# A change to a kernel

A Trainium2 kernel in raw Bass. Each change is traced through the code before it is run; then its result is given, and at the end why.

## The inputs

From the reference program:

~~~python
kernel_name = 'mk_prb_d4_jaxref_r8_773fc1'
~~~

The reference program's inputs, by name, type and shape:

~~~text
L0_attn_x: float32 [8, 256, 128]
L0_attn_Wq: float32 [128, 128]
L0_attn_Wk: float32 [128, 128]
L0_attn_Wv: float32 [128, 128]
L0_attn_Wo: float32 [128, 128]
L0_attn_bo: float32 [128]
L0_attn_Wf: float32 [8, 64]
L0_attn_bf: float32 [64]
L0_ffn_router_gate: float32 [128, 8]
L0_ffn_gate_w: float32 [8, 128, 512]
L0_ffn_up_w: float32 [8, 128, 512]
L0_ffn_down_w: float32 [8, 512, 128]
L1_attn_w_kv_down: float32 [128, 128]
L1_attn_w_kv_up: float32 [128, 2048]
L1_attn_w_q: float32 [128, 1024]
L1_attn_w_out: float32 [1024, 128]
L1_ffn_wg: float32 [128, 8]
L1_ffn_W1: float32 [8, 128, 512]
L1_ffn_b1: float32 [8, 512]
L1_ffn_W2: float32 [8, 512, 128]
L1_ffn_b2: float32 [8, 128]
L2_attn_Wq: float32 [128, 128]
L2_attn_bq: float32 [128]
L2_attn_Wk: float32 [128, 128]
L2_attn_bk: float32 [128]
L2_ffn_router_w: float32 [8, 128]
L2_ffn_w1: float32 [8, 128, 512]
L2_ffn_b1: float32 [8, 512]
L2_ffn_w2: float32 [8, 512, 128]
L2_ffn_b2: float32 [8, 128]
L3_attn_gain: float32 []
L3_attn_w_q: float32 [128, 128]
L3_attn_w_k: float32 [128, 128]
L3_attn_w_v: float32 [128, 128]
L3_attn_w_o: float32 [128, 128]
L3_ffn_W_r: float32 [128, 128]
L3_ffn_W_k: float32 [128, 128]
L3_ffn_W_v: float32 [128, 128]
L3_ffn_mu_r: float32 [128]
L3_ffn_mu_k: float32 [128]
~~~

## The kernel

This version passes the check below. Parts that the changes do not touch are left out, as marked.

~~~python
from contextlib import ExitStack, contextmanager
import numpy as np
import concourse.bass as bass
from concourse import mybir
ALU = mybir.AluOpType
ACT = mybir.ActivationFunctionType
AX = mybir.AxisListType
F32 = mybir.dt.float32
BF16 = mybir.dt.bfloat16
I32 = mybir.dt.int32
P = 128
BATCHES = 8
SEQ = 256
D = 128
TOKENS = BATCHES * SEQ
TILES = TOKENS // P
HEADS = 16
# ... lines 18 to 26 left out
HS = 64
LAG = 2
# ... lines 29 to 38 left out
    B.used_semaphores = list(handles.values())
# ... lines 40 to 47 left out
def setup(nc, I, B):
    with phase(nc, B, "setup", "x_in w_in zeroed rows_zero made ints wf_ready feat_psum feat_sbuf wt_psum wt_sbuf const") as (block, s):
        @block.sync
        def _(sp):
# ... lines 52 to 54 left out
            for half in range(2):
                sp.dma_start(B.bf_col[half * FEAT:(half + 1) * FEAT, :], columns(I["L0_attn_bf"])).then_inc(s["w_in"], 16)
# ... lines 57 to 63 left out
            for h in range(HEADS):
# ... lines 65 to 68 left out
        def _(pool):
            nc.gpsimd.memset(B.zeros[:, :], 0.0).then_inc(s["zeroed"], 1)
            nc.gpsimd.memset(B.wf_diag[:, :], 0.0).then_inc(s["zeroed"], 1)
            nc.gpsimd.memset(B.ident[:, :], 0.0).then_inc(s["made"], 1)
            nc.gpsimd.memset(B.ones[:, :], 1.0).then_inc(s["made"], 1)
            nc.gpsimd.memset(B.ident_b[:, :], 0.0).then_inc(s["made"], 1)
            nc.gpsimd.memset(B.causal_b[:, :], 0.0).then_inc(s["made"], 1)
            pool.wait_ge(s["made"], 4)
            for m in (B.ident, B.ident_b):
                nc.gpsimd.affine_select(out=m[:, :], in_=m[:, :], compare_op=ALU.not_equal, fill=1.0, base=0,
                                        pattern=[[-1, P]], channel_multiplier=1).then_inc(s["made"], 1)
            nc.gpsimd.affine_select(out=B.causal_b[:, :], in_=B.causal_b[:, :], compare_op=ALU.is_ge, fill=NEG, base=0,
                                    pattern=[[-1, P]], channel_multiplier=1).then_inc(s["made"], 1)
            v = B.same_head[:, :].rearrange("p (h j) -> p h j", j=8)
            ones = B.ones[:, :].rearrange("p (h j) -> p h j", j=8)
            nc.gpsimd.affine_select(out=v, in_=ones, compare_op=ALU.is_ge, fill=0.0, base=0,
                                    pattern=[[-8, HEADS], [0, 8]], channel_multiplier=1).then_inc(s["made"], 1)
            pool.wait_ge(s["made"], 8)
            nc.gpsimd.affine_select(out=v, in_=v, compare_op=ALU.is_ge, fill=0.0, base=7,
                                    pattern=[[8, HEADS], [0, 8]], channel_multiplier=-1).then_inc(s["made"], 1)
            pool.wait_ge(s["made"], 9)
            nc.gpsimd.tensor_copy(B.head_mask[:, :], v[:, :, 0]).then_inc(s["made"], 1)
            nc.gpsimd.iota(B.expert_m8[:, :, :], pattern=[[0, TILES], [1, EXPERTS]], base=-EXPERTS, channel_multiplier=0,
                           allow_small_or_imprecise_dtypes=True).then_inc(s["ints"], 1)
            nc.gpsimd.iota(B.int_a[:, :], pattern=[[1, P]], base=P, channel_multiplier=-1).then_inc(s["ints"], 1)
            nc.gpsimd.iota(B.int_b[:, :], pattern=[[0, 1]], base=0, channel_multiplier=1).then_inc(s["ints"], 1)
# ... lines 95 to 101 stand in the diff
            nc.gpsimd.affine_select(out=B.low_expert[:, :], in_=B.same_expert[:, :], compare_op=ALU.is_gt, fill=0.0,
                                    base=0, pattern=[[1, P]], channel_multiplier=-1).then_inc(s["ints"], 1)
        @block.vector
        def _(dve):
            dve.wait_ge(s["ints"], 3 + GATE_BITS)
            nc.vector.tensor_scalar(B.int_a[:, :], B.int_a[:, :], 7, None, ALU.bitwise_and).then_inc(s["const"], 1)
            nc.vector.tensor_scalar(B.int_b[:, :], B.int_b[:, :], 7, None, ALU.bitwise_and).then_inc(s["const"], 1)
            dve.wait_ge(s["const"], 2)
            nc.vector.tensor_scalar(B.same_expert[:, :], B.int_a[:, :], 0.0, None, ALU.is_equal).then_inc(s["const"], 1)
            nc.vector.tensor_copy(B.own_expert[:, :], B.int_b[:, :]).then_inc(s["const"], 1)
            nc.vector.tensor_copy(B.gate_bits_f[:, :], B.gate_bits[:, :]).then_inc(s["const"], 1)
            dve.wait_ge(s["made"], 9)
            nc.vector.tensor_scalar(B.not_same_head[:, :], B.same_head[:, :], -1.0, -NEG, ALU.add, ALU.mult).then_inc(s["const"], 1)
            for n in range(4):
                dve.wait_ge(s["feat_psum"], n + 1)
                w, half = (B.wqf, B.wkf)[n // 2], n % 2
                nc.vector.tensor_copy(w[:, half * 512:half * 512 + 512], B.ps[:, n % 2, :]).then_inc(s["feat_sbuf"], 1)
        @block.scalar
        def _(act):
            act.wait_ge(s["zeroed"], 1)
            for rows, cap, parts in ((B.rows0, CAP0, 4), (B.rows1, CAP1, 2), (B.rows2, CAP2, 2)):
                n = EXPERTS * cap * D // P // parts
                flat = rows.rearrange("r d -> (r d)").rearrange("(p a) -> p a", p=P)
# ... lines 125 to 127 left out
            nc.scalar.activation(B.wqt[:, :, :], B.ps[:, 2, 0:256].rearrange("p (a b) -> p a b", a=2),
                                 ACT.Copy).then_inc(s["wt_sbuf"], 1)
            act.wait_ge(s["rows_zero"], 16 * 8)
        @block.tensor
        def _(pe):
            pe.wait_ge(s["w_in"], 16 * 11)
            pe.wait_ge(s["made"], 5)
            for n, w in enumerate((B.wq0, B.wk0)):
                nc.tensor.transpose(B.ps[:, 2, n * P:(n + 1) * P], w[:, :], B.ident[:, :]).then_inc(s["wt_psum"], 1)
            pe.wait_ge(s["wt_sbuf"], 1)
            pe.wait_ge(s["wf_ready"], 16 * HEADS)
# ... lines 139 to 143 left out
def norm_and_route(nc, B, layer, cap):
    ps_t, ps_log, ps_te, ps_col = B.ps[:, 0:2, :], B.ps[:, 2, 0:P], B.ps[:, 3, 0:P], B.ps[:, 4, :]
    ps_te2 = B.ps[:, 5, 0:P]
    with phase(nc, B, f"route{layer}", "link centred squared var rstd xn xt_psum xt logits shifted exp onehot te_psum counted "
# ... lines 148 to 150 left out
        def _(act):
            def transposed(g):
                act.wait_ge(s["xt_psum"], g + 1)
                nc.scalar.activation(B.xn_t[:, g * 512:(g + 1) * 512], ps_t[:, g % 2, :], ACT.Copy).then_inc(s["xt"], 1)
# ... lines 155 to 163 left out
            if layer < 3:
                act.wait_ge(s["shifted"], 1)
                nc.scalar.activation(B.r_exp[:, :, :], B.r_a[:, :, :], ACT.Exp).then_inc(s["exp"], 1)
# ... lines 167 to 173 left out
        def _(pe):
# ... lines 175 to 193 left out
            nc.tensor.transpose(ps_te, B.r_choice[:, :, :].rearrange("p t e -> p (t e)"), B.ident[:, :]).then_inc(s["te_psum"], 1)
# ... lines 195 to 207 left out
            nc.tensor.transpose(ps_te2, B.te_slot[:, :], B.ident[:, :]).then_inc(s["slots_tok"], 1)
        @block.vector
        def _(dve):
# ... lines 211 to 217 left out
            def centre(g):
# ... lines 219 to 221 left out
                nc.vector.tensor_tensor(B.xn[:, t, :], B.x_res[:, t, :], per_tile(B.mean[:, t], D), ALU.add).then_inc(s["centred"], 1)
            def spread(g):
# ... lines 224 to 227 left out
                nc.vector.tensor_scalar(B.variance[:, t], B.variance[:, t], 1.0 / D, LN_EPS, ALU.mult, ALU.add).then_inc(s["var"], 1)
            def scale(g):
                t = group(g)
                dve.wait_ge(s["rstd"], g + 1)
                nc.vector.tensor_tensor(B.xn[:, t, :], B.xn[:, t, :], per_tile(B.rstd[:, t], D), ALU.mult).then_inc(s["xn"], 1)
# ... lines 233 to 257 left out
            if layer == 0:
# ... lines 259 to 273 left out
                with dve.Fori(0, GATE_BITS) as n:
                    bit = bass.ds(n, 1)
                    nc.vector.tensor_tensor(B.thr_try[:, :], B.thr[:, :], B.gate_bits[:, bit], ALU.bitwise_or).then_inc(s["link"], 1)
                    dve.wait_ge(s["link"], base + 3 * n + 1)
                    nc.vector.tensor_scalar(junk[:, :], te[:, :], B.thr_try[:, :].bitcast(F32), None, ALU.is_ge, ALU.add,
                                            accum_out=B.c_count[:, :]).then_inc(s["loop_cnt"], 1)
# ... lines 280 to 283 left out
                    nc.vector.tensor_tensor(B.thr[:, :], B.thr[:, :], B.thr_add[:, :], ALU.bitwise_or).then_inc(s["link"], 1)
# ... lines 285 to 287 left out
                nc.vector.tensor_scalar(keep[:, :], te[:, :], thr, None, ALU.is_gt, ALU.add,
                                        accum_out=B.c_above[:, :]).then_inc(s["counted"], 1)
# ... lines 290 to 292 left out
                nc.vector.tensor_reduce(B.c_ties[:, :], B.te_tie[:, :], AX.X, ALU.add).then_inc(s["counted"], 1)
# ... lines 294 to 306 left out
            nc.vector.tensor_reduce(B.c_kept[:, :], keep[:, :], AX.X, ALU.add).then_inc(s["counted"], 1)
# ... lines 308 to 332 left out
def linear_attention(nc, I, B):
    names = ("link scattered x_staged q_psum q_sbuf k_psum k_bias k_relu v_psum v_sbuf kv_psum kv_sbuf num_psum num_sbuf "
             "t_psum t_sbuf o_psum added w_next")
    ps = B.ps
    with phase(nc, B, "linear", names) as (block, s):
# ... lines 338 to 341 left out
        def _(act):
            with act.Fori(0, BATCHES) as b:
                act.wait_ge(s["v_psum"], b)
                act.nop()
                nc.scalar.activation(B.x_b[:, 0:SEQ], B.xn_t[:, bass.ds(b * SEQ, SEQ)], ACT.Copy).then_inc(s["x_staged"], 1)
                for j in range(4):
                    act.wait_ge(s["q_psum"], 4 * b + j + 1)
                    nc.scalar.activation(B.qf[:, 2 * j:2 * j + 2, :].rearrange("p a b -> p (a b)"), ps[:, j % 2, :], ACT.Relu,
                                         bias=B.bf_col[:, :]).then_inc(s["q_sbuf"], 1)
# ... lines 351 to 355 left out
                nc.scalar.activation(B.o_t[:, :, :].rearrange("p a b -> p (a b)"), ps[:, 7, 0:256], ACT.Copy).then_inc(s["t_sbuf"], 1)
        @block.tensor
        def _(pe):
            with pe.Fori(0, BATCHES) as b:
                pe.wait_ge(s["x_staged"], b + 1)
# ... lines 361 to 375 left out
                last.then_inc(s["v_psum"], 1)
# ... lines 377 to 392 left out
                for t in range(2):
                    last = nc.tensor.transpose(ps[:, 7, t * P:(t + 1) * P], B.o_nat[:, t, :], B.ident[:, :])
# ... lines 395 to 399 left out
                last.then_inc(s["o_psum"], 1)
        @block.vector
        def _(dve):
            with dve.Fori(0, BATCHES) as b:
                for j in range(4):
                    dve.wait_ge(s["k_psum"], 4 * b + j + 1)
                    nc.vector.tensor_tensor(B.kf[:, j // 2, (j % 2) * 512:(j % 2) * 512 + 512].rearrange("p (h f) -> p h f", f=FEAT),
                                            ps[:, 2 + j % 2, :].rearrange("p (h f) -> p h f", f=FEAT),
                                            B.bf_row[:, :].unsqueeze(1).to_broadcast([P, 8, FEAT]), ALU.add).then_inc(s["k_bias"], 1)
                dve.wait_ge(s["v_psum"], b + 1)
# ... lines 410 to 416 left out
                nc.vector.tensor_scalar(B.den[:, :], num[:, :, 8], 1e-6, None, ALU.max).then_inc(s["link"], 1)
                dve.wait_ge(s["link"], 2 * b + 1)
                nc.vector.reciprocal(B.den[:, :], B.den[:, :]).then_inc(s["link"], 1)
                dve.wait_ge(s["link"], 2 * b + 2)
                nc.vector.tensor_tensor(B.o_nat[:, :, :].rearrange("p t (h d) -> p (t h) d", d=8), num[:, :, 0:8],
                                        per_tile(B.den[:, :], 8), ALU.mult).then_inc(s["num_sbuf"], 1)
                dve.wait_ge(s["o_psum"], b + 1)
                xb = B.x_res[:, bass.ds(2 * b, 2), :]
                nc.vector.tensor_tensor(xb, xb, ps[:, 7, 256:512].rearrange("p (t d) -> p t d", d=D), ALU.add).then_inc(s["added"], 1)
        @block.sync
        def _(sp):
            for dst, src in ((B.w_kv_down[:, :], I["L1_attn_w_kv_down"]), (B.w_q[:, :], I["L1_attn_w_q"]),
                             (B.w_kv_up[:, :], I["L1_attn_w_kv_up"]), (B.w_out[:, :, :], I["L1_attn_w_out"].rearrange("(c p) d -> p c d", p=P))):
                sp.dma_start(dst, src).then_inc(s["w_next"], 16)
            sp.wait_ge(s["w_next"], 16 * 4)
def latent_attention(nc, I, B):
# ... lines 433 to 439 stand in the diff
            return (g % 2) * 2 + hh
        @block.sync
        def _(sp):
            loads = [(B.wq2[:, :], I["L2_attn_Wq"]), (B.wk2[:, :], I["L2_attn_Wk"]), (B.bq2[:, :], columns(I["L2_attn_bq"])),
                     (B.bk2[:, :], columns(I["L2_attn_bk"])), (B.bk2_row[:, :], row_on_all(I["L2_attn_bk"])),
                     (B.gain[:, :], row_on_all(I["L3_attn_gain"]))]
            loads += [(B.w3[:, n, :], w) for n, w in enumerate((I["L3_attn_w_q"], I["L3_attn_w_k"], I["L3_attn_w_v"], I["L3_attn_w_o"],
                                                                I["L3_ffn_W_r"], I["L3_ffn_W_k"], I["L3_ffn_W_v"]))]
            loads += [(B.mu[:, 0:1], columns(I["L3_ffn_mu_r"])), (B.mu[:, 1:2], columns(I["L3_ffn_mu_k"]))]
            for dst, src in loads:
                sp.dma_start(dst, src).then_inc(s["w_next"], 16)
            sp.wait_ge(s["w_next"], 16 * len(loads))
        @block.gpsimd
        def _(pool):
            scatter_rows(nc, pool, B, B.rows1, 1, EXPERTS * CAP1, s["scattered"])
        @block.tensor
        def _(pe):
            def projection(b, piece, parts):
                if piece >= 4:
                    pe.wait_ge(s["proj_a"], PIECES_A * b + piece - 3)
                bank = piece % 4
                for lo, hi, w, x in parts:
                    last = nc.tensor.matmul(ps[:, bank, lo:hi], w, x, start=True, stop=True)
                last.then_inc(s["proj_psum"], 1)
            def scores(b, g):
                n = G * b + g
# ... lines 466 to 483 stand in the diff
                                                   B.ident[:, :])
                last.then_inc(s["p_psum"], 1)
            def values(b, g):
# ... lines 487 to 506 stand in the diff
                    projection(b, 1 + c, [(i * SEQ, (i + 1) * SEQ, B.w_q[:, (2 * c + i) * P:(2 * c + i + 1) * P], x)
                                          for i in range(2)])
                pe.wait_ge(s["proj_a"], PIECES_A * b + 1)
# ... lines 510 to 606 stand in the diff
    SCALE = float(D) ** -0.5
    names = "link scattered x_staged proj_psum qk_sbuf v_sbuf wide s_psum maxed exped p_psum p_sbuf y_psum y_norm added scaled"
    with phase(nc, B, "small", names) as (block, s):
        def score_bank(g, hh):
            return (g % 2) * 2 + hh
        @block.gpsimd
        def _(pool):
            scatter_rows(nc, pool, B, B.rows2, 1, EXPERTS * CAP2, s["scattered"])
        @block.tensor
        def _(pe):
            def scores(b, g):
                n = G * b + g
                if g >= 2:
                    pe.wait_ge(s["exped"], n - 1)
                pe.wait_ge(s["wide"], n + 1)
                for hh in range(2):
                    for q in range(2):
                        last = nc.tensor.matmul(ps[:, score_bank(g, hh), q * SEQ:(q + 1) * SEQ],
                                                B.q_wide[:, 2 * g + hh, q * P:(q + 1) * P], B.k2_t[:, :], start=True, stop=True)
                last.then_inc(s["s_psum"], 1)
            def transposes(b, g):
                n = G * b + g
                pe.wait_ge(s["exped"], n + 1)
                pe.wait_ge(s["p_sbuf"], n)
                for hh in range(2):
                    for j in range(4):
                        last = nc.tensor.transpose(ps[:, 4 + hh, j * P:(j + 1) * P], B.p_nat[:, g % 2, hh, j * P:(j + 1) * P],
                                                   B.ident[:, :])
                last.then_inc(s["p_psum"], 1)
            def values(b, g):
                n = G * b + g
                pe.wait_ge(s["p_sbuf"], n + 1)
                if g >= 2:
                    pe.wait_ge(s["y_norm"], n - 1)
                for q in range(2):
                    for hh in range(2):
                        lo = 18 * q + 9 * hh
                        for k in range(2):
                            last = nc.tensor.matmul(ps[:, 6 + g % 2, lo:lo + 9], B.p_t[:, g % 2, hh, (2 * q + k) * P:(2 * q + k + 1) * P],
                                                    B.va0[:, k, 2 * g + hh, :], start=k == 0, stop=k == 1)
                last.then_inc(s["y_psum"], 1)
            with pe.Fori(0, BATCHES) as b:
                pe.wait_ge(s["x_staged"], b + 1)
                pe.wait_ge(s["y_norm"], G * b)
                for n, w in enumerate((B.wq2, B.wk2)):
                    nc.tensor.matmul(ps[:, 7, n * SEQ:(n + 1) * SEQ], w[:, :], B.x_b[:, 0:SEQ], start=True, stop=True)\
                        .then_inc(s["proj_psum"], 1)
                pe.wait_ge(s["exped"], G * b)
# ... lines 655 to 657 left out
                last.then_inc(s["proj_psum"], 1)
# ... lines 659 to 668 left out
        def _(act):
            act.wait_ge(s["scaled"], 1)
            with act.Fori(0, BATCHES) as b:
                act.wait_ge(s["proj_psum"], 3 * b)
                act.nop()
                nc.scalar.activation(B.x_b[:, 0:SEQ], B.xn_t[:, bass.ds(b * SEQ, SEQ)], ACT.Copy).then_inc(s["x_staged"], 1)
                act.wait_ge(s["proj_psum"], 3 * b + 2)
                nc.scalar.activation(B.q2_t[:, :], ps[:, 7, 0:SEQ], ACT.Identity, bias=B.bq2_scaled[:, :], scale=SCALE).then_inc(s["qk_sbuf"], 1)
                nc.scalar.activation(B.k2_t[:, :], ps[:, 7, SEQ:2 * SEQ], ACT.Identity, bias=B.bk2[:, :]).then_inc(s["qk_sbuf"], 1)
# ... lines 678 to 684 left out
                for g in range(G):
                    n = G * b + g
                    act.wait_ge(s["maxed"], n + 1)
                    if g >= 2:
                        act.wait_ge(s["p_psum"], n - 1)
                    for hh in range(2):
                        for q in range(2):
                            last = nc.scalar.activation(B.p_nat[:, g % 2, hh, q * SEQ:(q + 1) * SEQ],
                                                        ps[:, score_bank(g, hh), q * SEQ:(q + 1) * SEQ], ACT.Exp,
                                                        bias=B.neg_max2[:, g % 2, 2 * hh + q:2 * hh + q + 1])
                    last.then_inc(s["exped"], 1)
# ... lines 696 to 698 left out
        def _(dve):
            nc.vector.tensor_scalar(B.bq2_scaled[:, :], B.bq2[:, :], SCALE, None, ALU.mult).then_inc(s["scaled"], 1)
            with dve.Fori(0, BATCHES) as b:
                dve.wait_ge(s["proj_psum"], 3 * b + 3)
# ... lines 703 to 705 left out
                for g in range(G + LAG + 1):
                    if g < G:
                        n = G * b + g
                        dve.wait_ge(s["s_psum"], n + 1)
                        bank = ps[:, score_bank(g, 0):score_bank(g, 0) + 2, :].rearrange("p a (q k) -> p (a q) k", k=SEQ)
                        nc.vector.tensor_reduce(B.neg_max2[:, g % 2, :], bank, AX.X, ALU.max, negate=True).then_inc(s["maxed"], 1)
                    if LAG <= g < G + LAG:
                        n = G * b + g - LAG
                        dve.wait_ge(s["p_psum"], n + 1)
                        if g - LAG >= 2:
                            dve.wait_ge(s["y_psum"], n - 1)
                        nc.vector.tensor_copy(B.p_t[:, (g - LAG) % 2, :, :], ps[:, 4:6, :]).then_inc(s["p_sbuf"], 1)
                    if g > LAG:
                        n = G * b + g - LAG - 1
                        k = g - LAG - 1
                        dve.wait_ge(s["y_psum"], n + 1)
                        y = ps[:, 6 + k % 2, 0:36].rearrange("p (t h d) -> p t h d", t=2, d=9)
                        dve.wait_ge(s["y_norm"], n)
                        nc.vector.reciprocal(B.rden[:, :, :], y[:, :, :, 8]).then_inc(s["link"], 1)
                        dve.wait_ge(s["link"], n + 1)
                        nc.vector.tensor_tensor(B.o_nat[:, :, :].rearrange("p t (h d) -> p t h d", d=8)[:, :, 2 * k:2 * k + 2, :],
                                                y[:, :, :, 0:8], B.rden[:, :, :].unsqueeze(3).to_broadcast([P, 2, 2, 8]),
                                                ALU.mult).then_inc(s["y_norm"], 1)
                dve.wait_ge(s["y_norm"], G * (b + 1))
                xb = B.x_res[:, bass.ds(2 * b, 2), :]
                nc.vector.tensor_tensor(xb, xb, B.o_nat[:, :, :], ALU.add).then_inc(s["added"], 1)
                dve.wait_ge(s["added"], b + 1)
def layer3_weights(nc, B):
    ps = B.ps
    with phase(nc, B, "weights3", "squared summed rooted link normed t_psum t_sbuf") as (block, s):
        @block.scalar
        def _(act):
            for n in range(4):
                nc.scalar.activation(B.squares[:, 0, n * P:(n + 1) * P], B.w3[:, n, :], ACT.Square).then_inc(s["squared"], 1)
            act.wait_ge(s["summed"], 1)
            nc.scalar.activation(B.w_norm[:, :], B.w_norm[:, :], ACT.Sqrt, scale=1.0 / D).then_inc(s["rooted"], 1)
            for n in range(2):
                act.wait_ge(s["t_psum"], n + 1)
                m = 4 if n == 0 else 3
                nc.scalar.activation(B.w3_t[:, 4 * n:4 * n + m, :].rearrange("p a b -> p (a b)"), ps[:, n, 0:m * P],
                                     ACT.Copy).then_inc(s["t_sbuf"], 1)
        @block.vector
        def _(dve):
# ... lines 749 to 754 left out
            nc.vector.tensor_reduce(B.w_norm[:, :], B.squares[:, 0, :].rearrange("p (n d) -> p n d", d=D), AX.X, ALU.add).then_inc(s["summed"], 1)
# ... lines 756 to 762 left out
            nc.vector.tensor_tensor(B.w3[:, 0:4, :], B.w3[:, 0:4, :], per_tile(B.w_norm[:, :], D), ALU.mult).then_inc(s["normed"], 1)
        @block.tensor
        def _(pe):
            pe.wait_ge(s["normed"], 1)
# ... lines 767 to 770 left out
def channel_attention_and_mix(nc, B, out):
    ps = B.ps
    names = ("x_staged qk_psum v_psum squared summed rooted link qk_norm v_sbuf s_psum shifted exped a_ready at_psum at_sbuf "
             "ot_psum ot_sbuf out_psum mixed_pre mixed r_psum k_psum tanhed k_relu k_sq kv_psum stored added")
    with phase(nc, B, "channel", names) as (block, s):
        @block.sync
        def _(sp):
            with sp.Fori(0, BATCHES) as b:
                sp.wait_ge(s["added"], b + 1)
# ... lines 780 to 783 left out
        def _(pool):
            with pool.Fori(0, BATCHES) as b:
                pool.wait_ge(s["x_staged"], b + 1)
                for n in range(2):
                    nc.gpsimd.tensor_tensor(B.mix_pre[:, n, :], B.x_b[:, 0:SEQ], B.mu[:, 2 + n:3 + n].to_broadcast([P, SEQ]), ALU.mult).then_inc(s["mixed_pre"], 1)
# ... lines 789 to 791 left out
        def _(act):
            with act.Fori(0, BATCHES) as b:
                act.wait_ge(s["v_psum"], b)
                act.wait_ge(s["mixed"], 2 * b)
                act.nop()
                nc.scalar.activation(B.x_b[:, 1:SEQ + 1], B.xn_t[:, bass.ds(b * SEQ, SEQ)], ACT.Copy).then_inc(s["x_staged"], 1)
                act.wait_ge(s["qk_psum"], b + 1)
                nc.scalar.activation(B.squares[:, 0, :], ps[:, 0, :], ACT.Square).then_inc(s["squared"], 1)
                act.wait_ge(s["v_psum"], b + 1)
                nc.scalar.activation(B.v3_t[:, :], ps[:, 1, 0:SEQ], ACT.Copy).then_inc(s["v_sbuf"], 1)
# ... lines 802 to 805 left out
                act.wait_ge(s["summed"], b + 1)
                nc.scalar.activation(B.qk_len[:, :], B.qk_len[:, :], ACT.Sqrt, scale=1.0 / 8).then_inc(s["rooted"], 1)
                act.wait_ge(s["shifted"], b + 1)
                nc.scalar.activation(B.a_nat[:, :], B.a_nat[:, :], ACT.Exp, bias=B.a_max[:, :], scale=SEQ ** -0.5,
                                     accum_out=B.a_sum[:, :]).then_inc(s["exped"], 1)
                act.wait_ge(s["at_psum"], b + 1)
                nc.scalar.activation(B.a_t[:, :], ps[:, 2, P:2 * P], ACT.Copy).then_inc(s["at_sbuf"], 1)
                act.wait_ge(s["ot_psum"], b + 1)
                nc.scalar.activation(B.o3_t[:, :], ps[:, 3, 0:SEQ], ACT.Copy).then_inc(s["ot_sbuf"], 1)
# ... lines 815 to 823 left out
                nc.tensor.matmul(ps[:, 1, 0:SEQ], B.w3_t[:, 2, :], B.x_b[:, 1:SEQ + 1], start=True, stop=True).then_inc(s["v_psum"], 1)
# ... lines 825 to 850 left out
        def _(dve):
            LINKS = 9
            with dve.Fori(0, BATCHES) as b:
# ... lines 854 to 882 left out
                xb, xn = B.x_res[:, bass.ds(2 * b, 2), :], B.xn[:, bass.ds(2 * b, 2), :]
# ... lines 884 to 889 left out
                nc.vector.tensor_tensor(xb, xb, B.o_nat[:, :, :], ALU.add).then_inc(s["added"], 1)
def experts(nc, I, B, layer, cap, rows_n, rows, outs):
    tiles = cap // rows_n
    gated = layer == 0
    half = cap // 2 if gated else cap
    names = ("w0 w1 xe0 xe1 b0 b1 xt_psum0 xt_psum1 xt h_psum h_act h y_psum0 y_psum1 y y_out0 y_out1 bt_psum bt bcol b_in")
    ps = B.ps
# ... lines 897 to 901 left out
    with phase(nc, B, f"experts{layer}", names) as (block, s):
        w_in, xe_in, b_in2 = (s["w0"], s["w1"]), (s["xe0"], s["xe1"]), (s["b0"], s["b1"])
        xt_psum, y_psum, y_out = (s["xt_psum0"], s["xt_psum1"]), (s["y_psum0"], s["y_psum1"]), (s["y_out0"], s["y_out1"])
# ... lines 905 to 908 left out
        def _(sp):
            if not gated:
                sp.dma_start(B.b_rows[:, :], b_up.rearrange("e (c p) -> (e c) p", p=P)).then_inc(s["b_in"], 16)
            with sp.Fori(0, EXPERTS // 2) as i:
                for k in range(2):
# ... lines 914 to 917 left out
                    sp.wait_ge(y_psum[k], i)
# ... lines 919 to 922 left out
                    if not gated:
                        sp.wait_ge(y_out[k], 16 * i)
                        sp.dma_start(B.b_down[:, k, :], b_down[bass.ds(e, 1)].broadcast_to([P, D])).then_inc(b_in2[k], 16)
        @block.tensor
        def _(pe):
            if not gated:
                pe.wait_ge(s["b_in"], 16)
                nc.tensor.transpose(ps[:, 2, 0:EXPERTS * FCH], B.b_rows[:, :], B.ident[0:32, 0:32]).then_inc(s["bt_psum"], 1)
                pe.wait_ge(s["bt"], 1)
            with pe.Fori(0, EXPERTS // 2) as i:
                for k in range(2):
# ... lines 934 to 942 left out
                    for m in range(steps):
                        c, a = (m // 2, (m % 2) * half) if gated else (m, 0)
                        bank = 2 + (m % 2) * 2 if gated else 2 + m % 2
# ... lines 946 to 957 left out
                    last.then_inc(y_psum[k], 1)
        @block.scalar
        def _(act):
            with act.Fori(0, EXPERTS // 2) as i:
                for k in range(2):
                    n = 2 * i + k
                    if gated:
                        for m in range(steps):
                            act.wait_ge(s["h_psum"], steps * n + m + 1)
                            act.wait_ge(s["h"], steps * n + max(m - 1, 0))
                            nc.scalar.activation(B.h_gate[:, m % 2, 0:half], ps[:, 2 + (m % 2) * 2, 0:half], ACT.Silu).then_inc(s["h_act"], 1)
                    else:
                        act.wait_ge(s["bcol"], n + 1)
                        act.wait_ge(y_psum[1 - k], i + k)
                        for m in range(steps):
                            act.wait_ge(s["h_psum"], steps * n + m + 1)
                            nc.scalar.activation(B.h_t[:, m, 0:cap], ps[:, 2 + m % 2, 0:cap], ACT.Gelu,
                                                 bias=B.b_up[:, k, m:m + 1]).then_inc(s["h"], 1)
        @block.vector
        def _(dve):
# ... lines 978 to 981 left out
            with dve.Fori(0, EXPERTS // 2) as i:
                for k in range(2):
# ... lines 984 to 989 left out
                    if gated:
                        dve.wait_ge(y_psum[1 - k], i + k)
                        for m in range(steps):
                            c, a = m // 2, (m % 2) * half
                            dve.wait_ge(s["h_act"], steps * n + m + 1)
                            nc.vector.tensor_tensor(B.h_t[:, c, a:a + half], ps[:, 3 + (m % 2) * 2, 0:half],
                                                    B.h_gate[:, m % 2, 0:half], ALU.mult).then_inc(s["h"], 1)
                    dve.wait_ge(y_psum[k], i + 1)
# ... lines 998 to 1045 left out
def build(nc, I, out):
    with ExitStack() as ctx:
        B = Buffers()
        B.used_semaphores = []
        def sb(name, shape, dt=F32):
            return ctx.enter_context(nc.sbuf_tensor(name, shape, dt))
        B.ps = ctx.enter_context(nc.psum_tensor("ps", [P, 8, 512], F32))
        B.x_res = sb("x_res", [P, TILES, D])
        B.xn = sb("xn", [P, TILES, D])
        B.xn_t = sb("xn_t", [P, TOKENS])
        B.ident = sb("ident", [P, P])
        B.ones = sb("ones", [P, P])
        B.same_head = sb("same_head", [P, P])
        B.not_same_head = sb("not_same_head", [P, P])
        B.same_expert = sb("same_expert", [P, P])
        B.low_expert = sb("low_expert", [P, P])
        B.bo_row = sb("bo_row", [P, P])
        B.te_val = sb("te_val", [P, P])
        B.te_keep = sb("te_keep", [P, P])
        B.te_junk = sb("te_junk", [P, P])
        B.te_tie = sb("te_tie", [P, P])
        B.te_rank = sb("te_rank", [P, P])
        B.te_slot = sb("te_slot", [P, P])
        B.wq0 = sb("wq0", [P, P])
        B.wk0 = sb("wk0", [P, P])
        B.wv0 = sb("wv0", [P, P])
        B.wo0 = sb("wo0", [P, P])
        B.ident_b = sb("ident_b", [P, P], BF16)
        B.causal_b = sb("causal_b", [P, P], BF16)
        B.router = sb("router", [P, 3, EXPERTS])
        B.bf_col = sb("bf_col", [P, 1])
        B.bf_row = sb("bf_row", [P, FEAT])
        B.wqf = sb("wqf", [P, HEADS * FEAT])
        B.wkf = sb("wkf", [P, HEADS * FEAT])
        B.wqt = sb("wqt", [P, 2, P])
        B.head_mask = sb("head_mask", [P, HEADS])
        B.expert_m8 = sb("expert_m8", [P, TILES, EXPERTS])
        B.r_a = sb("r_a", [P, TILES, EXPERTS])
        B.r_exp = sb("r_exp", [P, TILES, EXPERTS])
        B.r_prob = sb("r_prob", [P, TILES, EXPERTS])
        B.r_choice = sb("r_choice", [P, TILES, EXPERTS])
        B.r_one = sb("r_one", [P, 2, TILES, EXPERTS])
        B.int_a = sb("int_a", [P, P], I32)
        B.int_b = sb("int_b", [P, 1], I32)
        B.own_expert = sb("own_expert", [P, 1])
        B.gate_bits = sb("gate_bits", [P, GATE_BITS], I32)
        B.gate_bits_f = sb("gate_bits_f", [P, GATE_BITS])
        B.half_neg = sb("half_neg", [P, TILES])
        B.mean = sb("mean", [P, TILES])
        B.variance = sb("variance", [P, TILES])
        B.rstd = sb("rstd", [P, TILES])
        B.v_a = sb("v_a", [P, TILES])
        B.v_b = sb("v_b", [P, TILES])
        B.squares = sb("squares", [P, 2, 512])
        B.gate = sb("gate", [P, 2, TILES])
        B.to_slot = sb("to_slot", [P, 2, TILES], I32)
        B.from_slot = sb("from_slot", [P, 2, TILES], I32)
        B.c_count = sb("c_count", [P, 1])
        B.c_above = sb("c_above", [P, 1])
        B.c_ties = sb("c_ties", [P, 1])
        B.c_kept = sb("c_kept", [P, 1])
        B.c_room = sb("c_room", [P, 1])
        B.c_start = sb("c_start", [P, 1])
        B.thr = sb("thr", [P, 1], I32)
        B.thr_try = sb("thr_try", [P, 1], I32)
        B.thr_add = sb("thr_add", [P, 1], I32)
        B.x_b = sb("x_b", [P, SEQ + 1])
        B.va0 = sb("va0", [P, 2, HEADS, 9])
        B.kv0 = sb("kv0", [P, PAIRS, 18])
        B.den = sb("den", [P, 2 * HEADS])
        B.o_nat = sb("o_nat", [P, 2, D])
        B.o_t = sb("o_t", [P, 2, D])
        B.w_kv_down = sb("w_kv_down", [P, P])
        B.w_kv_up = sb("w_kv_up", [P, 2 * HEADS * HS])
        B.w_q = sb("w_q", [P, HEADS * HS])
        B.w_out = sb("w_out", [P, 8, D])
# ... lines 1122 to 1129 stand in the diff
        B.rden = sb("rden", [P, 2, 2])
        B.p_t = sb("p_t", [P, 2, 2, 512])
        B.wq2 = sb("wq2", [P, P])
        B.wk2 = sb("wk2", [P, P])
        B.bk2_row = sb("bk2_row", [P, P])
        B.bq2 = sb("bq2", [P, 1])
        B.bk2 = sb("bk2", [P, 1])
        B.bq2_scaled = sb("bq2_scaled", [P, 1])
        B.q2_t = sb("q2_t", [P, SEQ])
        B.k2_t = sb("k2_t", [P, SEQ])
        B.neg_max2 = sb("neg_max2", [P, 2, 4])
        B.gain = sb("gain", [P, 1])
        B.gain_s = sb("gain_s", [P, 1])
        B.w3 = sb("w3", [P, 7, D])
        B.w3_t = sb("w3_t", [P, 7, D])
        B.mu = sb("mu", [P, 4])
        B.w_norm = sb("w_norm", [P, 4])
        B.mix_pre = sb("mix_pre", [P, 2, SEQ])
        B.mix = sb("mix", [P, 2, SEQ])
        B.k_act = sb("k_act", [P, SEQ])
        B.r_gate = sb("r_gate", [P, SEQ])
        B.v3_t = sb("v3_t", [P, SEQ])
        B.qk_len = sb("qk_len", [P, 4 * HEADS])
        B.qk = sb("qk", [P, 2, SEQ])
        B.a_nat = sb("a_nat", [P, P])
        B.a_t = sb("a_t", [P, P])
        B.a_max = sb("a_max", [P, 1])
        B.a_sum = sb("a_sum", [P, 1])
        B.o3_t = sb("o3_t", [P, SEQ])
        B.xe = sb("xe", [P, 2, 5, D])
        B.xe_t = sb("xe_t", [P, CAP0])
        B.h_t = sb("h_t", [P, FCH, CAP0])
        B.h_gate = sb("h_gate", [P, 2, CAP0 // 2])
        B.w_up = sb("w_up", [P, 2, 2, FF])
        B.w_down = sb("w_down", [P, 2, FCH, D])
        B.ye = sb("ye", [P, 2, 5, D])
        B.b_rows = sb("b_rows", [EXPERTS * FCH, P])
        B.b_cols = sb("b_cols", [P, EXPERTS * FCH])
        B.b_up = sb("b_up", [P, 2, FCH])
        B.b_down = sb("b_down", [P, 2, D])
        arena = sb("arena", [P, 2 * TILES * D])
        B.qf = arena[:, 0:PAIRS * SEQ].rearrange("p (a b) -> p a b", a=PAIRS)
        B.kf = arena[:, PAIRS * SEQ:PAIRS * SEQ + 2 * HEADS * FEAT].rearrange("p (a b) -> p a b", a=2)
        B.q_wide = arena[:, :].rearrange("p (h q) -> p h q", h=HEADS)
        B.back = arena[:, :].rearrange("p (k t d) -> p k t d", k=2, t=TILES)
        B.zeros = B.q_t[:, :, :].rearrange("p a b -> p (a b)")[:, 0:1536]
        B.wf_diag = B.y_nat[:, 0, :]
        def slots(name, cap):
            return nc.dram_tensor(name, [EXPERTS * cap, D], F32, kind="Internal").ap()
        B.rows0 = slots("rows0", CAP0)
        B.rows1 = slots("rows1", CAP1)
        B.rows2 = slots("rows2", CAP2)
        B.outs0 = slots("outs0", CAP0)
        B.outs1 = slots("outs1", CAP1)
        B.outs2 = slots("outs2", CAP2)
# ... lines 1185 to 1227 left out
~~~

## The check

Each version is built for the chip and then run in the instruction-level simulator with its race detector on. The run must end, and the outputs must be finite and agree with the reference within bounds. A version can fail by a data race, a semaphore race, a deadlock, NaN or inf, wrong values, a read of memory that it has not written, or a refusal by the build. The simulator fills memory that was never written with NaN and refuses most reads of bytes that still belong to an earlier tile. The race detector takes semaphore waits and drains, with what follows from them, as order. Queue order serves between TensorE's matmuls and transposes, except in the row-tile case below; on another engine it does not order a compute instruction's write after an earlier compute instruction's read, whatever the distance. It also counts as data races, when nothing orders them, two engines on one PSUM bank and 32-partition quadrant, reads included; two matmuls from different row tiles of one tiling mode into one bank and quadrant; and two Pool instructions in which different Q7 cores both read or both write the same 16 partitions, the cores being counted from each operand's start partition. A wait on an engine's compute instruction covers its earlier compute instructions. Most reads of SBUF or PSUM bytes last written under another tensor's name are refused, padding included.

## Change 1, to the kernel above

~~~diff
--- before.py
+++ after.py
@@ -95,7 +95,6 @@
             for n in range(GATE_BITS):
                 nc.gpsimd.memset(B.gate_bits[:, n:n + 1], 1 << (GATE_BITS - 1 - n)).then_inc(s["ints"], 1)
             nc.gpsimd.memset(B.va0[:, :, :, 8:9], 1.0).then_inc(s["ints"], 1)
-            nc.gpsimd.memset(B.v_nat[:, :, :, HS:HS + 1], 1.0).then_inc(s["ints"], 1)
             nc.gpsimd.memset(B.kv0[:, :, :], 0.0).then_inc(s["ints"], 1)
             nc.gpsimd.memset(B.half_neg[:, :], -0.5).then_inc(s["ints"], 1)
             pool.wait_ge(s["const"], 3)
@@ -433,7 +432,7 @@
     ps = B.ps
     G = HEADS // 2
     PIECES_A, PIECES_V = 9, 4
-    names = ("link scattered x_staged proj_psum proj_a proj_v s_psum maxed exped p_psum p_sbuf y_psum y_norm yt_psum yt_sbuf "
+    names = ("scattered x_staged proj_psum proj_a v_psum proj_v s_psum maxed exped p_psum p_sbuf summed normed y_psum y_sbuf "
              "o_psum added w_next")
     with phase(nc, B, "latent", names) as (block, s):
         def score_bank(g, hh):
@@ -466,18 +465,20 @@
                 if g >= 2:
                     pe.wait_ge(s["exped"], n - 1)
                 for hh in range(2):
-                    h = 2 * g + hh
                     rows = slice(HS * hh, HS * hh + HS)
                     bank = ps[:, score_bank(g, hh), :]
-                    for q, lo, hi in ((0, 0, P), (1, P, 3 * P)):
-                        nc.tensor.matmul(bank[:, lo:hi], B.q_t[rows, g, q * P:(q + 1) * P], B.k_t[rows, g, 0:hi - lo],
-                                         start=True, stop=False)
-                        last = nc.tensor.matmul(bank[:, hi - P:hi], B.ident_b[:, :], B.causal_b[:, :], start=False, stop=True)
+                    for q, lo, keys in ((1, 0, SEQ), (0, SEQ, P)):
+                        nc.tensor.matmul(bank[:, lo:lo + keys], B.q_t[rows, g, q * P:(q + 1) * P], B.k_t[rows, g, 0:keys],
+                                         start=q == 1, stop=False)
+                    last = nc.tensor.matmul(bank[:, P:3 * P].rearrange("p (a k) -> p a k", a=2), B.ident_b[:, :],
+                                            B.causal_b[:, :].unsqueeze(1).to_broadcast([P, 2, P]), start=False, stop=True)
                 last.then_inc(s["s_psum"], 1)
             def transposes(b, g):
                 n = G * b + g
-                pe.wait_ge(s["exped"], n + 1)
+                pe.wait_ge(s["normed"], n + 1)
                 pe.wait_ge(s["p_sbuf"], n)
+                if g == 0:
+                    pe.wait_ge(s["proj_v"], PIECES_V * b + 2)
                 for hh in range(2):
                     for j in range(3):
                         last = nc.tensor.transpose(ps[:, 4 + hh, j * P:(j + 1) * P], B.p_nat[:, g % 2, hh, j * P:(j + 1) * P],
@@ -487,20 +488,27 @@
                 n = G * b + g
                 pe.wait_ge(s["p_sbuf"], n + 1)
                 if g >= 2:
-                    pe.wait_ge(s["y_norm"], n - 1)
+                    pe.wait_ge(s["y_sbuf"], n - 1)
+                else:
+                    pe.wait_ge(s["proj_v"], PIECES_V * (b + 1))
                 for hh in range(2):
                     h = 2 * g + hh
-                    y = ps[:, 6 + g % 2, :]
-                    lo = 65 * hh
-                    nc.tensor.matmul(y[:, lo:lo + 65], B.p_t[:, g % 2, hh, 0:P], B.v_nat[:, 0, h, :], start=True, stop=True)
-                    lo += 130
-                    nc.tensor.matmul(y[:, lo:lo + 65], B.p_t[:, g % 2, hh, P:2 * P], B.v_nat[:, 0, h, :], start=True, stop=False)
-                    last = nc.tensor.matmul(y[:, lo:lo + 65], B.p_t[:, g % 2, hh, 2 * P:3 * P], B.v_nat[:, 1, h, :],
-                                            start=False, stop=True)
+                    y = ps[HS * hh:HS * hh + HS, 6 + g % 2, :]
+                    p = B.p_t[:, g % 2, hh, :]
+                    nc.tensor.matmul(y[:, 0:SEQ].rearrange("p (a q) -> p a q", a=2), B.v_nat[:, 0, h, :],
+                                     p[:, 0:4 * P].rearrange("p (a q) -> p a q", a=4)[:, 0:3:2, :], start=True, stop=False)
+                    last = nc.tensor.matmul(y[:, 0:P], B.v_nat[:, 1, h, :], p[:, P:2 * P], start=False, stop=True)
                 last.then_inc(s["y_psum"], 1)
+            def v_projection(b, c):
+                t, half = c // 2, c % 2
+                if c == 1:
+                    pe.wait_ge(s["added"], b)
+                nc.tensor.matmul(ps[:, 4 + c, :], B.latent[:, t * P:(t + 1) * P],
+                                 B.w_kv_up[:, HEADS * HS + 512 * half:HEADS * HS + 512 * half + 512],
+                                 start=True, stop=True).then_inc(s["v_psum"], 1)
             with pe.Fori(0, BATCHES) as b:
                 pe.wait_ge(s["x_staged"], b + 1)
-                pe.wait_ge(s["yt_sbuf"], 4 * b)
+                pe.wait_ge(s["exped"], G * b)
                 x = B.x_b[:, 0:SEQ]
                 projection(b, 0, [(0, SEQ, B.w_kv_down[:, :], x)])
                 for c in range(4):
@@ -510,97 +518,98 @@
                 for c in range(4):
                     projection(b, 5 + c, [(i * SEQ, (i + 1) * SEQ, B.w_kv_up[:, (2 * c + i) * P:(2 * c + i + 1) * P], B.latent[:, :])
                                           for i in range(2)])
-                for c in range(4):
-                    t, half = c // 2, c % 2
-                    projection(b, 9 + c, [(0, 512, B.latent[:, t * P:(t + 1) * P],
-                                           B.w_kv_up[:, HEADS * HS + 512 * half:HEADS * HS + 512 * half + 512])])
                 pe.wait_ge(s["proj_a"], PIECES_A * (b + 1))
-                pe.wait_ge(s["proj_v"], PIECES_V * (b + 1))
-                pe.wait_ge(s["added"], b)
                 for g in range(G + LAG + 1):
                     if g < G:
                         scores(b, g)
+                    if g < 3:
+                        v_projection(b, g)
                     if LAG <= g < G + LAG:
                         transposes(b, g - LAG)
+                    if g == 2:
+                        v_projection(b, 3)
                     if g > LAG:
                         values(b, g - LAG - 1)
-                pe.wait_ge(s["y_norm"], G * (b + 1))
-                for q in range(4):
-                    t, half = q // 2, q % 2
-                    for c in range(4):
-                        last = nc.tensor.transpose(ps[:, q, c * P:(c + 1) * P],
-                                                   B.y_nat[:, t, (4 * half + c) * P:(4 * half + c + 1) * P], B.ident[:, :])
-                    last.then_inc(s["yt_psum"], 1)
                 for t in range(2):
-                    pe.wait_ge(s["yt_sbuf"], 4 * b + 2 * t + 2)
                     for c in range(8):
-                        last = nc.tensor.matmul(ps[:, 6, t * P:(t + 1) * P], B.y_t[:, t, c, :], B.w_out[:, c, :],
+                        pe.wait_ge(s["y_sbuf"], G * b + c + 1)
+                        last = nc.tensor.matmul(ps[:, 5, t * P:(t + 1) * P], B.y_t[:, 1 - t, c, :], B.w_out[:, c, :],
                                                 start=c == 0, stop=c == 7)
                 last.then_inc(s["o_psum"], 1)
         @block.scalar
         def _(act):
             with act.Fori(0, BATCHES) as b:
-                act.wait_ge(s["proj_psum"], 13 * b)
+                act.wait_ge(s["proj_psum"], PIECES_A * b)
                 act.nop()
                 nc.scalar.activation(B.x_b[:, 0:SEQ], B.xn_t[:, bass.ds(b * SEQ, SEQ)], ACT.Copy).then_inc(s["x_staged"], 1)
-                act.wait_ge(s["proj_psum"], 13 * b + 1)
+                act.wait_ge(s["proj_psum"], PIECES_A * b + 1)
+                act.wait_ge(s["v_psum"], PIECES_V * b)
                 nc.scalar.activation(B.latent[:, :], ps[:, 0, 0:SEQ], ACT.Copy).then_inc(s["proj_a"], 1)
-                for piece in range(1, 9):
-                    act.wait_ge(s["proj_psum"], 13 * b + piece + 1)
+                for piece in range(1, PIECES_A):
+                    act.wait_ge(s["proj_psum"], PIECES_A * b + piece + 1)
                     dst, c, scale = (B.q_t, piece - 1, HS ** -0.5) if piece < 5 else (B.k_t, piece - 5, 1.0)
                     nc.scalar.activation(dst[:, 2 * c:2 * c + 2, :].rearrange("p a b -> p (a b)"), ps[:, piece % 4, :], ACT.Copy,
                                          scale=scale).then_inc(s["proj_a"], 1)
-                for g in range(G):
-                    n = G * b + g
-                    act.wait_ge(s["maxed"], n + 1)
-                    if g >= 2:
-                        act.wait_ge(s["p_psum"], n - 1)
-                    for hh in range(2):
-                        for q, lo, hi in ((0, 0, P), (1, P, 3 * P)):
-                            last = nc.scalar.activation(B.p_nat[:, g % 2, hh, lo:hi], ps[:, score_bank(g, hh), lo:hi], ACT.Exp,
-                                                        bias=B.neg_max[:, g % 2, q, hh:hh + 1])
-                    last.then_inc(s["exped"], 1)
-                for q in range(4):
-                    t, half = q // 2, q % 2
-                    act.wait_ge(s["yt_psum"], 4 * b + q + 1)
-                    nc.scalar.activation(B.y_t[:, t, 4 * half:4 * half + 4, :].rearrange("p a b -> p (a b)"), ps[:, q, :],
-                                         ACT.Copy).then_inc(s["yt_sbuf"], 1)
+                for g in range(G + LAG + 1):
+                    if g < G:
+                        n = G * b + g
+                        act.wait_ge(s["maxed"], n + 1)
+                        if g >= 2:
+                            act.wait_ge(s["p_psum"], n - 1)
+                        for hh in range(2):
+                            for q, lo, hi in ((1, 0, SEQ), (0, SEQ, 3 * P)):
+                                last = nc.scalar.activation(B.p_nat[:, g % 2, hh, lo:hi], ps[:, score_bank(g, hh), lo:hi], ACT.Exp,
+                                                            bias=B.neg_max[:, g % 2, q, hh:hh + 1],
+                                                            accum_out=B.p_sum[:, g % 2, q, hh:hh + 1])
+                        last.then_inc(s["exped"], 1)
+                    if g > LAG:
+                        k = g - LAG - 1
+                        act.wait_ge(s["y_psum"], G * b + k + 1)
+                        if k == 0:
+                            act.wait_ge(s["o_psum"], b)
+                        nc.scalar.activation(B.y_t[:, :, k, :], ps[:, 6 + k % 2, 0:SEQ].rearrange("p (t q) -> p t q", t=2),
+                                             ACT.Copy).then_inc(s["y_sbuf"], 1)
         @block.vector
         def _(dve):
+            def v_copy(b, c):
+                t, half = c // 2, c % 2
+                dve.wait_ge(s["v_psum"], PIECES_V * b + c + 1)
+                nc.vector.tensor_copy(B.v_nat[:, t, 8 * half:8 * half + 8, :],
+                                      ps[:, 4 + c, :].rearrange("p (h d) -> p h d", d=HS)).then_inc(s["proj_v"], 1)
             with dve.Fori(0, BATCHES) as b:
-                for c in range(4):
-                    t, half = c // 2, c % 2
-                    dve.wait_ge(s["proj_psum"], 13 * b + 10 + c)
-                    nc.vector.tensor_copy(B.v_nat[:, t, 8 * half:8 * half + 8, 0:HS],
-                                          ps[:, (9 + c) % 4, :].rearrange("p (h d) -> p h d", d=HS)).then_inc(s["proj_v"], 1)
-                for g in range(G + LAG + 1):
+                for g in range(G + LAG):
                     if g < G:
                         n = G * b + g
                         dve.wait_ge(s["s_psum"], n + 1)
                         bank = ps[:, score_bank(g, 0):score_bank(g, 0) + 2, :]
-                        nc.vector.tensor_reduce(B.neg_max[:, g % 2, 0, :], bank[:, :, 0:P], AX.X, ALU.max, negate=True)
-                        nc.vector.tensor_reduce(B.neg_max[:, g % 2, 1, :], bank[:, :, P:3 * P], AX.X, ALU.max,
+                        nc.vector.tensor_reduce(B.neg_max[:, g % 2, 1, :], bank[:, :, 0:SEQ], AX.X, ALU.max, negate=True)
+                        nc.vector.tensor_reduce(B.neg_max[:, g % 2, 0, :], bank[:, :, SEQ:3 * P], AX.X, ALU.max,
                                                 negate=True).then_inc(s["maxed"], 1)
+                    if g < 2:
+                        v_copy(b, g)
+                    if 1 <= g <= G:
+                        k = g - 1
+                        dve.wait_ge(s["exped"], G * b + k + 1)
+                        nc.vector.reciprocal(B.p_sum[:, k % 2, :, :], B.p_sum[:, k % 2, :, :]).then_inc(s["summed"], 1)
+                        dve.wait_ge(s["summed"], G * b + k + 1)
+                        for hh in range(2):
+                            for q, lo, hi in ((1, 0, SEQ), (0, SEQ, 3 * P)):
+                                p = B.p_nat[:, k % 2, hh, lo:hi]
+                                last = nc.vector.tensor_scalar(p, p, B.p_sum[:, k % 2, q, hh:hh + 1], None, ALU.mult)
+                        last.then_inc(s["normed"], 1)
+                    if g == 2:
+                        v_copy(b, 2)
                     if LAG <= g < G + LAG:
-                        n = G * b + g - LAG
-                        dve.wait_ge(s["p_psum"], n + 1)
-                        if g - LAG >= 2:
-                            dve.wait_ge(s["y_psum"], n - 1)
-                        nc.vector.tensor_copy(B.p_t[:, (g - LAG) % 2, :, 0:3 * P], ps[:, 4:6, 0:3 * P]).then_inc(s["p_sbuf"], 1)
-                    if g > LAG:
-                        n = G * b + g - LAG - 1
-                        k = g - LAG - 1
-                        dve.wait_ge(s["y_psum"], n + 1)
-                        y = ps[:, 6 + k % 2, 0:260].rearrange("p (t h d) -> p t h d", t=2, d=65)
-                        dve.wait_ge(s["y_norm"], n)
-                        nc.vector.reciprocal(B.rden[:, :, :], y[:, :, :, HS]).then_inc(s["link"], 1)
-                        dve.wait_ge(s["link"], n + 1)
-                        nc.vector.tensor_tensor(B.y_nat[:, :, :].rearrange("p t (h d) -> p t h d", d=HS)[:, :, 2 * k:2 * k + 2, :],
-                                                y[:, :, :, 0:HS], B.rden[:, :, :].unsqueeze(3).to_broadcast([P, 2, 2, HS]),
-                                                ALU.mult).then_inc(s["y_norm"], 1)
+                        k = g - LAG
+                        dve.wait_ge(s["p_psum"], G * b + k + 1)
+                        if k >= 2:
+                            dve.wait_ge(s["y_psum"], G * b + k - 1)
+                        nc.vector.tensor_copy(B.p_t[:, k % 2, :, 0:3 * P], ps[:, 4:6, 0:3 * P]).then_inc(s["p_sbuf"], 1)
+                    if g == 2:
+                        v_copy(b, 3)
                 dve.wait_ge(s["o_psum"], b + 1)
                 xb = B.x_res[:, bass.ds(2 * b, 2), :]
-                nc.vector.tensor_tensor(xb, xb, ps[:, 6, 0:SEQ].rearrange("p (t d) -> p t d", d=D), ALU.add).then_inc(s["added"], 1)
+                nc.vector.tensor_tensor(xb, xb, ps[:, 5, 0:SEQ].rearrange("p (t d) -> p t d", d=D), ALU.add).then_inc(s["added"], 1)
 def small_head_attention(nc, B):
     ps = B.ps
     G = HEADS // 2
@@ -1122,8 +1131,9 @@
         B.latent = sb("latent", [P, SEQ])
         B.q_t = sb("q_t", [P, 8, SEQ])
         B.k_t = sb("k_t", [P, 8, SEQ])
-        B.v_nat = sb("v_nat", [P, 2, HEADS, HS + 1])
+        B.v_nat = sb("v_nat", [P, 2, HEADS, HS])
         B.neg_max = sb("neg_max", [P, 2, 2, 2])
+        B.p_sum = sb("p_sum", [P, 2, 2, 2])
         B.p_nat = sb("p_nat", [P, 2, 2, 512])
         B.y_nat = sb("y_nat", [P, 2, HEADS * HS])
         B.y_t = sb("y_t", [P, 2, 8, P])
~~~

### Trace

1. Hunks in order.
- Setup: the Pool memset of the ones column of `v_nat` goes; `ints` gets one increment fewer.
- Latent names: `link y_norm yt_psum yt_sbuf` go; `v_psum summed normed y_sbuf` come. The count stays 18.
- Scores: the bank becomes q=1 at columns 0:256 and q=0 at 256:384, with one causal matmul over 128:384.
- Transposes wait on `normed`, and on `proj_v` at g=0.
- Values: output is [64 dims, queries] on partitions 64*hh, banks 6 and 7.
- `v_projection` uses banks 4..7 inside the g loop; the output projection uses bank 5.
- ACT: exp gives `p_sum`, then the y copy into `y_t`.
- DVE: `v_copy`, reciprocal of `p_sum`, in-place scaling of `p_nat`, residual from bank 5.
- Buffers: `v_nat` loses a column, `p_sum` is new (32 bytes per partition).

2. Setup count. `dve.wait_ge(s["ints"], 3 + GATE_BITS)` counts three iotas and GATE_BITS memsets, all issued ahead of the removed line, so it is still met. Any wait on `ints` in the omitted lines is unseen. With 64 columns, does anything still need the ones column? `values` reads `B.v_nat[:, 0, h, :]`, 64 wide, all written by `v_copy`: t=c//2, heads 8*half..8*half+7. The four copies fill it.

3. Scores flags, g=0, hh=0, bank 0. The q=1 matmul has `start=q == 1`, so it clears the bits of the whole bank on all four quadrants and writes 0:256. The q=0 matmul has start False at 256:384, where bits are clear: overwrite. The third matmul adds to 128:384, viewed as two blocks: q=1 with keys 128:256, and q=0 with keys 0:128. These are exactly the two diagonal blocks. The moving operand is 256 columns with a broadcast step of 0; out is [128,2,128], in one bank. hh=1 uses row tile 64 but bank 1, so the two row tiles never share a bank; the mask matmul is a full 128-row one. Values agree with the old sums.

4. Softmax indices. DVE writes `neg_max[:, g % 2, 1, :]` from 0:SEQ and index 0 from SEQ:3*P; ACT reads index q for the same ranges. The accumulator goes to `p_sum[:, g % 2, q, hh:hh+1]`, four distinct columns, so reciprocal reads four written values. Scaling is by query row, since partitions are queries here. `accum_out` overwriting rather than adding is how `a_sum` is used in the channel phase, where the printed lines reset nothing per batch. The Trainium skill says the accumulator output sums along the free dim.

5. Same-engine read after write on DVE: reciprocal, then `dve.wait_ge(s["summed"], G * b + k + 1)`, then the scalings. The VectorE page warns that a pointer scalar is read stale without a semaphore; this wait closes it.

6. Transposed layout. j=0 is keys 0 × q1, j=1 keys 1 × q1, j=2 keys 0 × q0. `[:, 0:3:2, :]` takes blocks 0 and 2, so y columns 0:128 are q1 and 128:256 are q0; the second matmul adds keys 1 into 0:128. Block 3, unwritten in this phase, is not touched. Output partitions 64*hh to 64*hh+63 start at 0 or 64, legal column tiles; by the PSUM page `first_mm` clears only the quadrants written, so hh=1 leaves hh=0 alone. ACT copies to `y_t[:, :, k, :]` with index 0 = q1, and the output matmul reads `B.y_t[:, 1 - t, c, :]`. Feature c*128+64*hh+d equals h*64+d, matching `w_out`. Correct.

7. Banks 4..7 across uses. At batch b=1:
- bank 4: the last reader is the p_t copy of k=7; `values(0, 7)` waited on `p_sbuf` 8. Free.
- bank 5: the residual add; `pe.wait_ge(s["added"], b)` at c=1 closes it.
- banks 6 and 7: y copies; the output matmuls waited for `y_sbuf` 8.
- `transposes(1,0)` waits `proj_v` 6, so copies 0 and 1 are out of banks 4 and 5; `values` for g=0,1 wait `proj_v` 8.
- bank 5 at the end: `values(b,7)` waited for `p_sbuf` 8b+8, so the DVE copy is over before the output matmul.

For g=2, `values` waits `y_sbuf` n-1 = 8b+1, the copy of k=0 from bank 6. Right slot.

8. Banks 0..3. `exped` >= 8b precedes piece 0; exp follows both reductions through `maxed`. Pieces 4..8 wait `proj_a` 9b+1..9b+5. Before scores, `proj_a` 9(b+1). In the loop, scores(2) waits exped 8b+1.

9. SBUF reuse.
- `x_b`: ACT waits `proj_psum` 9b; v projections do not read it.
- `latent`: could batch b overwrite it while v_projection 3 of b-1 still reads? `act.wait_ge(s["v_psum"], PIECES_V * b)` prevents it.
- `q_t`, `k_t`: the `proj_psum` waits cover earlier scores.
- `p_nat`, `p_sum`: exp(g) waits `p_psum` n-1, i.e. transposes(g-2), which waited `normed`. For g=0,1 of a new batch, `maxed` is incremented by a DVE instruction issued after its earlier scalings and its `p_psum` 8b wait.
- `neg_max`: max(g) follows the `exped` wait for k=g-2 made in step g-1.
- `p_t`: k>=2 waits y_psum 8b+k-1 (values k-2); k<2 follows `o_psum`.
- `v_nat`: v_psum of batch b covers earlier `values`.
- `y_t`: k=0 waits `o_psum` b.

10. Does the new interleaving close a cycle? First batch: scores 0, v0, scores 1, v1 (added 0). DVE: max 0, copy 0, max 1, copy 1, norm 0 (exped 1). PE g=2: scores 2 (exped 1), v2, transposes 0 (normed 1, proj_v 2), v3. DVE g=2: max 2, norm 1 (exped 2), copy 2, p_t 0 (p_psum 1), copy 3. PE emits v3 after transposes 0 with no further wait, so copy 3 runs. PE g=3: scores 3 (exped 2), transposes 1 (normed 2, p_sbuf 1), values 0 (p_sbuf 1, proj_v 4). ACT g=3: exp 3 (maxed 4, p_psum 2), then y 0.

Middle, g=5: scores 5 needs exped 4; ACT gave that before y 0. transposes 3 needs normed 4 from DVE step 4; values 2 needs y_sbuf 1 and p_sbuf 3. DVE p_t 3 in step 5 needs p_psum 4 and y_psum 2, both earlier on PE. No cycle.

End: norm 7 at DVE g=8, p_t 7 at g=9; PE values 7 and ACT y 7 at g=10; the output waits y_sbuf 8b+8. `range(G + LAG)` on DVE omits only the now empty g=10. Counts per batch: proj_psum 9, v_psum 4, proj_v 4, the others 8.

11. Removed names: `link`, `y_norm`, `yt_*` have no remaining use in the printed latent phase. `y_nat` stays allocated for `wf_diag`. Each semaphore has one incrementing engine.

12. Weighing: nothing failing was found. The riskiest new access is `v_projection` into bank 5, which holds the previous batch's output projection; `pe.wait_ge(s["added"], b)` closes it. Next is the unstarted q=0 score matmul, closed by the bank-wide clear of the q=1 matmul. Remaining doubt lies in unseen waits on `ints` and in builder rules for the column tile. The forecast is a pass.

Verdict before the run: it passes the check (chance of passing: 88 in 100).

### Result

The version passed the check.

## Why change 1 passed

A near version failed with a data race:

~~~text
PsumBankConflict: PSUM bank conflict (core 0): PE WRITE(ps) and the earlier Activation READ(ps) both use PSUM bank 6, partitions 0-31, and nothing orders them: the earlier instruction is Activation instruction #220 and engine PE is only synchronized with Activation instructions through #219.
Prior Instruction I-2103 : ACT Activation wait:S[latent_y_psum]>=R[Activation_tmp_2080] out=[dt.float32@y_t_set+768:[[2048, 128], [1024, 2], [1, 128]]] in=[dt.float32@ps_set+3072:[[4096, 128], [1, 256]], 0, 1, 0] func=ActivationFunctionType.Copy  update:S[latent_y_sbuf]++1
[cut]
~~~

From that version to this one:

~~~diff
--- before.py
+++ after.py
@@ -502,5 +502,5 @@
             def v_projection(b, c):
                 t, half = c // 2, c % 2
-                if c == 2:
+                if c == 1:
                     pe.wait_ge(s["added"], b)
                 nc.tensor.matmul(ps[:, 4 + c, :], B.latent[:, t * P:(t + 1) * P],
@@ -534,5 +534,5 @@
                     for c in range(8):
                         pe.wait_ge(s["y_sbuf"], G * b + c + 1)
-                        last = nc.tensor.matmul(ps[:, 6, t * P:(t + 1) * P], B.y_t[:, 1 - t, c, :], B.w_out[:, c, :],
+                        last = nc.tensor.matmul(ps[:, 5, t * P:(t + 1) * P], B.y_t[:, 1 - t, c, :], B.w_out[:, c, :],
                                                 start=c == 0, stop=c == 7)
                 last.then_inc(s["o_psum"], 1)
@@ -610,5 +610,5 @@
                 dve.wait_ge(s["o_psum"], b + 1)
                 xb = B.x_res[:, bass.ds(2 * b, 2), :]
-                nc.vector.tensor_tensor(xb, xb, ps[:, 6, 0:SEQ].rearrange("p (t d) -> p t d", d=D), ALU.add).then_inc(s["added"], 1)
+                nc.vector.tensor_tensor(xb, xb, ps[:, 5, 0:SEQ].rearrange("p (t d) -> p t d", d=D), ALU.add).then_inc(s["added"], 1)
 def small_head_attention(nc, B):
     ps = B.ps
~~~

The easiest place to break is the bank that receives the output projection. Its first matmul waits only for `y_sbuf` 8b+1, and the last `values` (g=7) waited for 8b+6, so the copies k=0 to 5 are covered.

The near version wrote that matmul to `ps[:, 6, ...]`, and copy k=6 reads `ps[:, 6 + k % 2, 0:SEQ]`, also bank 6. Its count, 8b+7, had not been waited for. The message shows PE writing bank 6 beside an ACT Copy whose output `y_t_set+768` is the k=6 slot (6 × 128), with PE synchronized one Activation instruction short. It does not print the PE instruction, but the code leaves only the output matmul: it is PE's next write to bank 6 after `values` at g=6, and the next batch's `v_projection` 2 comes after the wait for 8b+8.

Here the target is bank 5, whose last reader is the p_t copy k=7. In `values` the line `pe.wait_ge(s["p_sbuf"], n + 1)` reaches 8b+8 at g=7, so that read is over. Bank 5 is then read by the residual add, and the next batch's `v_projection` 1 writes it; `if c == 1:` now places `pe.wait_ge(s["added"], b)` there.

The check's stated rule decides: two engines on one PSUM bank and quadrant need an order, reads included. The PSUM page makes the same collision a hardware error.

The trace in hindsight. The forecast was right. Step 7 decided it: "`values(b,7)` waited for `p_sbuf` 8b+8, so the DVE copy is over before the output matmul", together with the `added` wait ahead of `v_projection` 1. Recounted, both hold, as does its wait of 8b+1 for `values` at g=2.

One tally in step 10 is false: "the others 8" does not hold for `proj_a`, which counts 9 per batch, or for `x_staged`, `o_psum` and `added`, which count 1 each. The waits on `proj_a`, `o_psum` and `added` were counted rightly elsewhere, so the forecast does not rest on it.

The pass settles, for the simulator, the doubts of steps 2 and 12 about unseen waits on `ints` and the builder's acceptance of the column tiles. Step 4 rested partly on the channel phase's use of `a_sum` to hold that the accumulator overwrites; the result agrees with that.

To carry over. When an output moves to another PSUM bank in a loop that interleaves stages, list that bank's last reader before the write and its next writer after the final read, and count whether the waits already made reach each one.
